# A change to a kernel

A Trainium2 kernel in raw Bass for eight cores. Each change is traced through the code before it is run; then its result is given, and at the end why.

## The inputs

From the reference program:

~~~python
kernel_name = 'mk_flamingo_gated_d4_seqx_r8_5a6b1c'
~~~

The reference program's inputs, by name, type and shape, before any split over the cores:

~~~text
x: float32 [8, 56, 256]
ctx_2048: float32 [8, 1500, 256]
mask_BxS2_ik0: int32 [8, 1500]
mask_BxS2_bf1: bool [8, 1500]
g_xattn: float32 [4]
g_ffn: float32 [4]
L0_xattn_Wq: float32 [256, 256]
L0_xattn_bq: float32 [256]
L0_xattn_Wk: float32 [256, 256]
L0_xattn_bk: float32 [256]
L0_xattn_Wv: float32 [256, 256]
L0_xattn_bv: float32 [256]
L0_xattn_Wo: float32 [256, 256]
L0_xattn_bo: float32 [256]
L0_xattn_ln_gamma: float32 [256]
L0_xattn_ln_beta: float32 [256]
L0_xattn_residual_scale: float32 []
L0_ffn_w_gate_router: float32 [8, 256]
L0_ffn_w_gate_proj: float32 [8, 96, 256]
L0_ffn_w_up_proj: float32 [8, 96, 256]
L0_ffn_w_down_proj: float32 [8, 256, 96]
L1_xattn_Wq: float32 [256, 256]
L1_xattn_Wk: float32 [256, 64]
L1_xattn_Wv: float32 [256, 64]
L1_xattn_Wo: float32 [256, 256]
L1_ffn_gate_w: float32 [32, 256]
L1_ffn_Wg: float32 [32, 96, 256]
L1_ffn_Wu: float32 [32, 96, 256]
L1_ffn_Wd: float32 [32, 256, 96]
L2_xattn_Wq: float32 [256, 256]
L2_xattn_Wg: float32 [256, 256]
L2_xattn_bg: float32 [256]
L2_xattn_Wkv: float32 [512, 256]
L2_xattn_Wo: float32 [256, 256]
L2_ffn_W_router: float32 [256, 8]
L2_ffn_We_gate: float32 [8, 256, 176]
L2_ffn_We_up: float32 [8, 256, 176]
L2_ffn_We_down: float32 [8, 176, 256]
L2_ffn_Ws_gate: float32 [256, 352]
L2_ffn_Ws_up: float32 [256, 352]
L2_ffn_Ws_down: float32 [352, 256]
L3_xattn_Wq: float32 [256, 256]
L3_xattn_bq: float32 [256]
L3_xattn_Wkv: float32 [256, 512]
L3_xattn_bkv: float32 [512]
L3_xattn_Wp: float32 [256, 256]
L3_xattn_bp: float32 [256]
L3_ffn_wa: float32 [256, 16]
L3_ffn_rg: float32 [16, 256, 128]
L3_ffn_rgb: float32 [16, 128]
L3_ffn_rw1: float32 [16, 256, 128]
L3_ffn_rb1: float32 [16, 128]
L3_ffn_rw2: float32 [16, 128, 256]
L3_ffn_rb2: float32 [16, 256]
L3_ffn_sg: float32 [2, 256, 128]
L3_ffn_sgb: float32 [2, 128]
L3_ffn_sw1: float32 [2, 256, 128]
L3_ffn_sb1: float32 [2, 128]
L3_ffn_sw2: float32 [2, 128, 256]
L3_ffn_sb2: float32 [2, 256]
~~~

## The kernel

This version passes the check below. Parts that the changes do not touch are left out, as marked.

~~~python
import math
import numpy as np
import concourse.bass as bass
from concourse import mybir
from contextlib import ExitStack
FP32 = mybir.dt.float32
BF16 = mybir.dt.bfloat16
U32 = mybir.dt.uint32
I32 = mybir.dt.int32
U8 = mybir.dt.uint8
U16 = mybir.dt.uint16
I16 = mybir.dt.int16
# ... lines 13 to 17 left out
B, S, D = 8, 56, 256
TP = 64
P2 = 2 * TP
T = 1500
KP, KN = 125, 12
KC = 500
H, HD = 16, 16
# ... lines 25 to 31 left out
class Program:
    def __init__(self, nc, dram, out):
        self.nc, self.dram, self.out = nc, dram, out
        self.kept, self.region = ExitStack(), None
        self.dve_steps = self.tables = 0
    def sb(self, name, shape, dt=FP32):
        return (self.region or self.kept).enter_context(self.nc.sbuf_tensor(name, shape, dt))
    def sem(self, name):
        return self.kept.enter_context(self.nc.semaphore(name))
    def link(self, instruction):
# ... lines 42 to 47 stand in the diff
        self.nc.scalar.activation(self.table_trials[0:1, at:at + 1], self.half_mask[0:1, 0:1], function)
class Scratch:
    def __init__(self, P, name):
        self.P, self.name, self.stack = P, name, ExitStack()
    def sb(self, name, shape, dt=FP32):
        return self.stack.enter_context(self.P.nc.sbuf_tensor(f"{self.name}_{name}", shape, dt))
    def free(self):
        self.stack.close()
class Setup:
    def __init__(self, P):
        self.P = P
        P.x, P.xn = P.sb("x", [P2, D]), P.sb("xn", [P2, D])
        P.xnT = P.sb("xnT", [128, KT, P2])
        P.norm_stats, P.norm_mean_var = P.sb("norm_stats", [P2, 6]), P.sb("norm_mean_var", [P2, 2])
        P.norm_var_eps, P.norm_sd, P.norm_rstd = P.sb("norm_var_eps", [P2, 1]), P.sb("norm_sd", [P2, 1]), P.sb("norm_rstd", [P2, 1])
        P.ident, P.pair_sum = P.sb("ident", [128, 128]), P.sb("pair_sum", [128, 128])
        P.ident16 = P.sb("ident16", [128, 128], BF16)
        P.consts = P.sb("consts", [128, 4 + 32 + 2])
        P.head_mask, P.iota, P.half_mask = P.consts[:, 0:4], P.consts[:, 4:36], P.consts[:, 36:38]
        P.table_trials = P.sb("table_trials", [1, 32])
        self.raw = P.sb("raw_gates", [128, 9])
        P.gates = P.sb("gates", [128, 9])
        P.x_loaded, P.consts_loaded = P.sem("x_loaded"), P.sem("consts_loaded")
        P.ident16_ready, P.gates_done = P.sem("ident16_ready"), P.sem("gates_done")
        P.ctx_loaded = P.sem("ctx_loaded")
        P.x_done, P.dve_step = P.sem("x_done"), P.sem("dve_step")
        P.norm_var, P.norm_std, P.norm_xn = P.sem("norm_var"), P.sem("norm_std"), P.sem("norm_xn")
        P.norm_turned, P.xnT_ready = P.sem("norm_turned"), P.sem("xnT_ready")
    def sync(self, sp):
        P = self.P
# ... lines 78 to 84 left out
        P = self.P
        act.wait_ge(P.consts_loaded, 4 * 16)
        P.nc.scalar.activation(P.gates[:, 0:8], self.raw[:, 0:8], ACT.Tanh).then_inc(P.gates_done, 1)
    def vector(self, dve):
        P, nc = self.P, self.P.nc
        dve.wait_ge(P.consts_loaded, 4 * 16)
        nc.vector.tensor_scalar(P.gates[:, 8:9], self.raw[:, 8:9], 0.0, 0.3, ALU.max, ALU.min)
        nc.vector.tensor_copy(P.ident16[:], P.ident[:]).then_inc(P.ident16_ready, 1)
        dve.wait_ge(P.gates_done, 1)
        dve.wait_ge(P.x_loaded, 16)
# ... lines 95 to 102 stand in the diff
        dve.wait_ge(P.x_done, n)
        P.link(nc.vector.bn_stats(P.norm_stats[:], P.x[:]))
        P.link(nc.vector.bn_aggr(P.norm_mean_var[:], P.norm_stats[:]))
        nc.vector.tensor_scalar(P.norm_var_eps[:], P.norm_mean_var[:, 1:2], EPS_LN, None, ALU.add).then_inc(P.norm_var, 1)
        dve.wait_ge(P.norm_std, n)
        P.link(nc.vector.reciprocal(P.norm_rstd[:], P.norm_sd[:]))
        nc.vector.tensor_scalar(P.xn[:], P.x[:], P.norm_mean_var[:, 0:1], P.norm_rstd[:], ALU.subtract, ALU.mult).then_inc(P.norm_xn, 1)
        dve.wait_ge(P.norm_turned, n)
        nc.vector.tensor_copy(P.xnT[:, 0, :], self.turned[0]).then_inc(P.xnT_ready, 1)
    def scalar(self, act, next_function):
        self.root(act, next_function)
        self.copy(act)
    def root(self, act, next_function):
        P, nc, n = self.P, self.P.nc, self.n
        P.load_table(ACT.Sqrt)
        act.wait_ge(P.norm_var, n)
        nc.scalar.activation(P.norm_sd[:], P.norm_var_eps[:], ACT.Sqrt).then_inc(P.norm_std, 1)
        P.load_table(next_function)
    def copy(self, act):
        P, nc, n = self.P, self.P.nc, self.n
        act.wait_ge(P.norm_turned, n)
# ... lines 124 to 133 stand in the diff
        last.then_inc(P.norm_turned, 1)
class Weights:
    SHARED, EARLY_RING, LATE_RING = 4, 9, 7
    W_IN, W_DOWN = 2 * KT * 256, 2 * D
    def __init__(self, P, early_pairs):
        self.P, self.early_pairs = P, early_pairs
        P.weights = self
        self.early = [self.slot(r) for r in range(self.SHARED)]
        self.late = list(self.early)
        P.w_loaded = [P.sem(f"w_loaded{r}") for r in range(self.EARLY_RING)]
        P.up_done, P.down_done = P.sem("up_done"), P.sem("down_done")
    def slot(self, r):
        sb = self.P.sb
# ... lines 147 to 149 left out
    def allocate_late(self, keys, x3):
        shaped = lambda w_in, w_down: (w_in.rearrange("p (t c n) -> p t c n", t=2, c=KT), w_down.rearrange("p (t d) -> p t d", t=2))
        self.keys, self.x3 = keys, x3
        self.late.append(shaped(keys.wkv[:].rearrange("p c n -> p (c n)"), keys.bkv[:]))
        for r in range(2):
            at, end = r * (self.W_IN + self.W_DOWN), (r + 1) * (self.W_IN + self.W_DOWN)
            self.late.append(shaped(x3.early_free[:, at:at + self.W_IN], x3.early_free[:, at + self.W_IN:end]))
    def buffers(self, g):
        r, _ = self.place(g)
# ... lines 159 to 164 left out
    def sync(self, sp, ffn):
        P = self.P
        for i in range(ffn.n // 2):
            g, F = ffn.first + i, ffn.F
            r, _ = self.place(g)
            through = g - self.EARLY_RING + 1
            if g >= self.early_pairs:
                through = max(self.early_pairs, g - self.LATE_RING + 1)
                if r == self.SHARED:
                    sp.wait_ge(self.keys.row_ready, 1)
# ... lines 175 to 177 left out
            wait(sp, P.down_done, through)
            w_in, w_down = self.buffers(g)
# ... lines 180 to 192 stand in the diff
            self.b_in, self.b_down = sb("b_in", [n, 2 * F]), sb("b_down", [n, D])
        if k == 0:
            P.ffn_loaded = P.sem("ffn_loaded")
            P.router_done, P.logits_ready, P.exp_ready = P.sem("router_done"), P.sem("logits_ready"), P.sem("exp_ready")
            P.act_done, P.h_done, P.turn_done, P.hT_done = P.sem("act_done"), P.sem("h_done"), P.sem("turn_done"), P.sem("hT_done")
            P.acc_ready, P.comb_done = P.sem("acc_ready"), P.sem("comb_done")
            P.wT_wanted, P.wT_done, P.wT_ready = P.sem("wT_wanted"), P.sem("wT_done"), P.sem("wT_ready")
        if k == 0:
            P.act_g, P.h, P.hT, P.acc = P.sb("act_g", [P2, 2, 128]), P.sb("h", [P2, 2, 128]), P.sb("hT", [128, 2, P2]), P.sb("acc", [P2, D])
            P.route = P.sb("route", [P2, 4, 32])
            P.top, P.top_at, P.top_at_f = P.sb("top", [P2, 8]), P.sb("top_at", [P2, 8], U32), P.sb("top_at_f", [P2, 8])
            P.share, P.row_sums = P.sb("share", [P2, 2]), P.sb("row_sums", [P2, 3])
            P.w_blk, P.w_pair, P.w_blkT = P.sb("w_blk", [P2, 32]), P.sb("w_pair", [P2, 16]), P.sb("w_blkT", [32, P2])
        self.act_g, self.h, self.hT, self.acc = P.act_g[:, :, 0:F], P.h[:, :, 0:F], P.hT[0:F], P.acc
        self.logits, self.probs, self.tmp, self.w_e = (P.route[:, r, 0:E] for r in range(4))
        self.top, self.top_at, self.top_at_f, self.share = P.top, P.top_at, P.top_at_f, P.share
        self.rowmax, self.rowsum, self.rowinv = (P.row_sums[:, r:r + 1] for r in range(3))
        self.w_blk, self.w_pair, self.w_blkT = P.w_blk[:, 0:n], P.w_pair[:, 0:n // 2], P.w_blkT[0:n]
        self.up_ps = [P.ps[:, b, 0:2 * F] for b in self.UP_BANKS]
        self.turn_ps = [P.ps[0:F, 2 + b, 0:P2] for b in range(2)]
        self.acc_ps, self.comb_ps = P.ps[:, 4, 0:D], P.ps[:, 5, 0:D]
        self.logits_ps, self.wT_ps = P.ps[:, 6, 0:E], P.ps[0:n, 6, 128:128 + P2]
    def early_loads(self, sp):
        P, k = self.P, self.k
# ... lines 217 to 220 left out
    def tensor(self, pe):
        P, nc, F, k = self.P, self.P.nc, self.F, self.k
# ... lines 223 to 227 left out
        def up(i):
            g = self.first + i
            r, lap = P.weights.place(g)
            w_in, _ = P.weights.buffers(g)
            pe.wait_ge(P.w_loaded[r], 32 * lap)
            wait(pe, P.h_done, g - self.UP_RING + 1)
            for c in range(KT):
                for t in range(2):
                    last = nc.tensor.matmul(self.up_ps[i % self.UP_RING][t * TP:(t + 1) * TP], P.xnT[:, c, t * TP:(t + 1) * TP], w_in[:, t, c, 0:2 * F],
                                            start=(c == 0), stop=(c == KT - 1 and not self.biased))
            if self.biased:
                for t in range(2):
                    e = 2 * i + t
                    last = nc.tensor.matmul(self.up_ps[i % self.UP_RING][t * TP:(t + 1) * TP], P.ident[0:self.n, e:e + 1].broadcast_to([self.n, TP]),
# ... lines 242 to 248 left out
        def down(i):
            g = self.first + i
            pe.wait_ge(P.hT_done, g + 1)
            _, w_down = P.weights.buffers(g)
            for t in range(2):
                last = nc.tensor.matmul(self.acc_ps[t * TP:(t + 1) * TP], self.hT[:, i % 2, t * TP:(t + 1) * TP], w_down[0:F, t, :],
# ... lines 255 to 262 stand in the diff
                pe.wait_ge(P.wT_ready, 1)
                nc.tensor.matmul(self.acc_ps[0:TP], self.w_blkT[:, 0:TP], self.b_down[:], start=True, stop=False)
            if 0 <= i - self.LEAD < self.n // 2:
# ... lines 266 to 271 stand in the diff
        P, nc, F, k = self.P, self.P.nc, self.F, self.k
        gate_function = ACT.Gelu if self.biased else ACT.Silu
        self.norm.scalar(act, ACT.Sigmoid if self.routing == "sigmoid" else ACT.Exp)
# ... lines 275 to 297 left out
    def vector(self, dve):
        P, nc, E, k, link = self.P, self.P.nc, self.E, self.k, self.P.link
# ... lines 300 to 315 left out
        nc.vector.scalar_tensor_tensor(P.x[:], delta, P.gates[:, 4 + k:5 + k], P.x[:], ALU.mult, ALU.add).then_inc(P.x_done, 1)
    def route(self, dve):
        P, nc, E, k, link = self.P, self.P.nc, self.E, self.k, self.P.link
# ... lines 319 to 373 left out
class Xattn0:
    HH, HQ, VW, NB, RING = 8, 4, 32, 4, 3
    def __init__(self, P):
        self.P = P
        self.norm = Norm(P, 0)
        sb, sem = lambda name, *a: P.sb("x0_" + name, *a), lambda name: P.sem("x0_" + name)
        self.wq, self.wk, self.wv = sb("wq", [128, KT, D]), sb("wk", [128, KT, D]), sb("wv", [128, KT, D + 64])
        self.wo, self.den_pick = sb("wo", [128, self.NB, D]), sb("den_pick", [128, 128])
        self.bq, self.bk = sb("bq", [128, 2]), sb("bk", [128, 2])
        self.bv, self.bo, self.gamma, self.beta = (sb(n, [128, D]) for n in ("bv", "bo", "gamma", "beta"))
        self.mask_i = sb("mask_i", [KP, KN], I32)
        self.loaded, self.wk_loaded = sem("loaded"), sem("wk_loaded")
        self.q_done, self.q_ready, self.proj_done = sem("q_done"), sem("q_ready"), sem("proj_done")
        self.keys_taken, self.values_taken = sem("keys_taken"), sem("values_taken")
        self.qblk_ready, self.scale_ready, self.v_fill = sem("qblk_ready"), sem("scale_ready"), sem("v_fill")
        self.score_done, self.clip_done, self.exp_done, self.pv_done = sem("score_done"), sem("clip_done"), sem("exp_done"), sem("pv_done")
        self.num_done, self.den_done, self.taken, self.o_done = sem("num_done"), sem("den_done"), sem("taken"), sem("o_done")
        self.var_ready, self.std_ready = sem("var_ready"), sem("std_ready")
        self.score_ps = [P.ps[:, 3 + 2 * p:5 + 2 * p, :] for p in range(2)]
        self.out_ps = P.ps[:, 7, :]
    N_LOADS = 11
    def allocate(self):
        P = self.P
        s = Scratch(P, "x0")
        self.keep, self.escale, self.ebias = (s.sb(n, [KP, KN]) for n in ("keep", "escale", "ebias"))
# ... lines 399 to 424 left out
    def tensor(self, pe, next_layer):
        P, nc = self.P, self.P.nc
        pe.wait_ge(self.wk_loaded, 2 * 16)
        pe.wait_ge(P.ctx_loaded, 16)
        for u in range(6 + KN):
# ... lines 430 to 434 left out
            bank = P.ps[:, u % self.RING, :]
            if u < 6:
                h, c3 = u // 3, u % 3
# ... lines 438 to 445 left out
            last.then_inc(self.proj_done, 1)
# ... lines 447 to 454 left out
        def weigh(n):
            pe.wait_ge(self.exp_done, n + 1)
            for head in range(H):
                g, k = head % self.NB, head // self.NB
                h, r, a = head // self.HH, head // self.HQ % 2, head % self.HQ
                last = nc.tensor.matmul(self.out_ps[self.VW * g:self.VW * (g + 1), k * S:(k + 1) * S], self.v[:, n, head, :],
                                        self.probs[n % 2][:, r, h * self.HQ + a, :], start=(n == 0), stop=(n == KN - 1),
# ... lines 462 to 465 left out
        pe.wait_ge(self.values_taken, KN)
        pe.wait_ge(self.v_fill, 2)
        scores(0)
# ... lines 469 to 475 stand in the diff
        next_layer.project(pe, 0)
        pe.wait_ge(self.taken, 1)
        for k in range(self.NB):
            for t in range(2):
                last = nc.tensor.matmul(P.ps[t * TP:(t + 1) * TP, 0, 0:D], self.oT[:, k, :], self.wo[:, k, :], start=(k == 0), stop=(k == self.NB - 1))
# ... lines 481 to 484 left out
        P, nc = self.P, self.P.nc
# ... lines 486 to 491 left out
        P, nc = self.P, self.P.nc
# ... lines 493 to 501 left out
    def scalar(self, act, next_layer):
        P, nc = self.P, self.P.nc
        self.norm.root(act, ACT.Exp)
        act.wait_ge(self.wk_loaded, 2 * 16)
        for u in range(6):
            h, c3 = u // 3, u % 3
            act.wait_ge(self.proj_done, u + 1)
# ... lines 509 to 527 left out
    def vector(self, dve, next_layer):
        P, nc, link = self.P, self.P.nc, self.P.link
# ... lines 530 to 535 left out
        nc.vector.tensor_scalar(self.ebias[:], self.keep[:], -1.0, 50.0, ALU.add, ALU.mult).then_inc(self.scale_ready, 1)
        for u in range(6, 6 + KN):
            dve.wait_ge(self.proj_done, u + 1)
            bank = P.ps[0:KP, u % self.RING, :]
            nc.vector.tensor_tensor(self.v[:, u - 6, :, 0:HD], bank[:, 0:D].rearrange("p (h e) -> p h e", e=HD),
                                    self.bv[0:KP, :].rearrange("p (h e) -> p h e", e=HD), ALU.add).then_inc(self.values_taken, 1)
            nc.vector.tensor_copy(next_layer.v[:, u - 6, :, 0:HD], bank[:, D:D + 64].rearrange("p (g e) -> p g e", e=HD)).then_inc(next_layer.v_taken, 1)
# ... lines 543 to 548 left out
        dve.wait_ge(self.pv_done, KN)
# ... lines 550 to 561 left out
        link(nc.vector.tensor_tensor(delta[:], P.ps[:, 0, 0:D], self.bo[:], ALU.add))
# ... lines 563 to 565 left out
        nc.vector.tensor_scalar(self.var_eps[:], self.mean_var[:, 1:2], EPS_LN, None, ALU.add).then_inc(self.var_ready, 1)
# ... lines 567 to 570 left out
        link(nc.vector.tensor_tensor(delta[:], delta[:], self.beta[:], ALU.add))
        nc.vector.scalar_tensor_tensor(P.x[:], delta[:], P.gates[:, 0:1], P.x[:], ALU.mult, ALU.add).then_inc(P.x_done, 1)
class Xattn1:
    G, HG, GD, VW, MASKED, HIDDEN = 4, 4, 64, 32, -2.0 ** 100, -80.0
    PAIRS = 8
    THIRDS = 3
    WQ = 4 * S
# ... lines 578 to 589 stand in the diff
        self.proj_done, self.proj_taken, self.mask_ready, self.v_fill = sem("proj_done"), sem("proj_taken"), sem("mask_ready"), sem("v_fill")
        self.v_taken, self.q_done, self.q_taken = sem("v_taken"), sem("q_done"), sem("q_taken")
        self.first_done, self.max_done, self.pick_cleared, self.pick_ready = sem("first_done"), sem("max_done"), sem("pick_cleared"), sem("pick_ready")
        self.shift_done, self.shifted = sem("shift_done"), sem("shifted")
        self.score_done, self.exp_done, self.pv_done = sem("score_done"), sem("exp_done"), sem("pv_done")
        self.num_done, self.den_done, self.out_taken, self.o_done = sem("num_done"), sem("den_done"), sem("out_taken"), sem("o_done")
        self.shift_ps, self.out_ps, self.den_ps = P.ps[:, 6, 0:2 * P2], P.ps[:, 7, 0:self.WQ], P.ps[:, 7, 256:256 + self.WQ]
    def allocate_values(self):
        self.v = self.P.sb("x1_v", [KP, KN, self.G, self.VW])
    def allocate(self):
        P = self.P
        s = Scratch(P, "x1")
        self.qx, self.qx_shifted = s.sb("qx", [128, self.HG * TP]), s.sb("qx_shifted", [128, self.HG * TP])
        self.largest, self.pick = s.sb("largest", [P2, 2, self.THIRDS, self.G]), s.sb("pick", [P2, 2, 128])
        self.probs = [s.sb(f"probs{p}", [KP, self.G, self.WQ]) for p in range(2)]
        self.num, self.rden = s.sb("num", [128, self.WQ]), s.sb("rden", [128, self.WQ])
        self.oT = s.sb("oT", [128, self.HG, TP])
        s.free()
    def early_loads(self, sp):
# ... lines 609 to 615 stand in the diff
    def project(self, pe, c3):
        P, nc = self.P, self.P.nc
        if c3 == 0:
            pe.wait_ge(self.loaded, 16 * self.N_LOADS)
            pe.wait_ge(self.mask_ready, 1)
# ... lines 621 to 627 stand in the diff
        nc.scalar.activation(self.kx[:, c3 * KC:(c3 + 1) * KC], P.ps[:, 1 + c3, 0:KC], ACT.Copy).then_inc(self.proj_taken, 1)
# ... lines 629 to 635 stand in the diff
        nc = self.P.nc
        nc.gpsimd.memset(self.v[:, :, :, HD:], 0.0).then_inc(self.v_fill, 1)
# ... lines 638 to 647 left out
    def bank(self, u):
        slot, k = u // 2 % 4, u % 2
        return self.P.ps[:, 2 * slot + k, 0:KC]
    def tensor(self, pe):
        P, nc = self.P, self.P.nc
        self.norm.tensor(pe)
        pe.wait_ge(self.proj_taken, self.THIRDS)
        for a in range(self.HG):
# ... lines 656 to 673 stand in the diff
            wait(pe, self.exp_done, u - 2)
            for k in range(2):
# ... lines 676 to 680 left out
        def weigh(n):
            pe.wait_ge(self.exp_done, 2 * n + 2)
            for g in range(self.G):
                last = nc.tensor.matmul(self.out_ps[self.VW * g:self.VW * (g + 1), :], self.v[:, n, g, :], self.probs[n % 2][:, g, :],
                                        start=(n == 0), stop=(n == KN - 1), skip_group_check=True)
            last.then_inc(self.pv_done, 1)
        pe.wait_ge(self.v_taken, KN)
# ... lines 688 to 690 left out
        for n in range(KN):
            for u in (2 * n + 2, 2 * n + 3):
# ... lines 693 to 700 stand in the diff
                last = nc.tensor.matmul(P.ps[t * TP:(t + 1) * TP, 0, 0:D], self.oT[:, a, :], self.wo[:, a, :], start=(a == 0), stop=(a == self.HG - 1))
        last.then_inc(self.o_done, 1)
    def scalar(self, act):
        P, nc = self.P, self.P.nc
        self.norm.scalar(act, ACT.Exp)
        act.wait_ge(self.mask_ready, 1)
        for u in range(2 * KN):
# ... lines 708 to 712 left out
    def vector(self, dve):
        P, nc, link = self.P, self.P.nc, self.P.link
        self.norm.vector(dve)
# ... lines 716 to 718 left out
        nc.vector.scalar_tensor_tensor(self.qx[:], P.ps[:, 5, 0:self.HG * TP], 0.25, self.q_rows[:], ALU.mult, ALU.add).then_inc(self.q_taken, 1)
        dve.wait_ge(self.pick_cleared, 2)
        for v in range(self.THIRDS * self.G):
            g, c3, t = 2 * v % self.G, 2 * v // self.G % self.THIRDS, 2 * v // self.G // self.THIRDS
            dve.wait_ge(self.first_done, 2 * v + 2)
            nc.vector.tensor_reduce(self.largest[:, t, c3, g:g + 2], P.ps[:, 2 * (v % 4):2 * (v % 4) + 2, 0:KC], X_AXIS, ALU.max).then_inc(self.max_done, 1)
        dve.wait_ge(self.max_done, self.THIRDS * self.G)
# ... lines 726 to 728 left out
        nc.vector.tensor_tensor(self.qx_shifted[:], self.qx[:], self.shift_ps, ALU.add).then_inc(self.shifted, 1)
        dve.wait_ge(self.pv_done, KN)
# ... lines 731 to 736 left out
        nc.vector.scalar_tensor_tensor(P.x[:], P.ps[:, 0, 0:D], P.gates[:, 1:2], P.x[:], ALU.mult, ALU.add).then_inc(P.x_done, 1)
class Xattn2:
    RING = 3
# ... lines 740 to 746 stand in the diff
        self.loaded = sem("loaded")
        self.q_done, self.q_low, self.q_exp, self.gate_done, self.gate_ready = (sem(n) for n in ("q_done", "q_low", "q_exp", "gate_done", "gate_ready"))
        self.kv_done, self.low_done, self.relu_done, self.exp_done = (sem(n) for n in ("kv_done", "low_done", "relu_done", "exp_done"))
        self.fk_done, self.v_done, self.sum_done, self.sum_read = (sem(n) for n in ("fk_done", "v_done", "sum_done", "sum_read"))
        self.fq_ready, self.out_done, self.out_read, self.o_done = (sem(n) for n in ("fq_ready", "out_done", "out_read", "o_done"))
        self.sum_ps = [P.ps[:, 3 + h, :] for h in range(2)]
        self.k_ps, self.v_ps = [P.ps[0:KP, b, 0:D] for b in (0, 1)], [P.ps[0:KP, b, 0:D] for b in (2, 7)]
        self.q_ps, self.gate_ps = (P.ps[:, b, 0:2 * TP].rearrange("p (h t) -> p h t", h=2) for b in (5, 6))
        self.out_ps = P.ps[:, 5, 0:4 * TP].rearrange("p (h w t) -> p h w t", h=2, w=2)
    def allocate(self):
        P = self.P
# ... lines 758 to 764 left out
    def early_loads(self, sp):
        dram = self.P.dram
        for name, t in (("wkv", self.wkv), ("wq", self.wq), ("wg", self.wg), ("wo", self.wo)):
            sp.dma_start(t[:], dram[f"x2_{name}"].rearrange("(c p) n -> p c n", p=128)).then_inc(self.loaded, 16)
        sp.dma_start(self.bg[:], dram["x2_bg"]).then_inc(self.loaded, 16)
# ... lines 770 to 775 stand in the diff
            wait(pe, self.v_done, n - 1)
            wait(pe, self.low_done, n - 1)
            for c in range(KT):
                for w, bank in enumerate((self.k_ps, self.v_ps)):
                    last = nc.tensor.matmul(bank[n % 2], P.ctxT[:, c, n * KP:(n + 1) * KP], self.wkv[:, c, w * D:(w + 1) * D],
                                            start=(c == 0), stop=(c == KT - 1))
            last.then_inc(self.kv_done, 1)
        def summarise(n):
            pe.wait_ge(self.fk_done, n + 1)
            for h in range(2):
                last = nc.tensor.matmul(self.sum_ps[h][:, 0:129], self.fk[n % self.RING][:, h * 128:(h + 1) * 128], self.vx[n % self.RING][:, h, :],
                                        start=(n == 0), stop=(n == KN - 1))
            last.then_inc(self.sum_done, 1)
        project(0)
        self.norm.tensor(pe)
        for bank, weights, done in ((self.q_ps, self.wq, self.q_done), (self.gate_ps, self.wg, self.gate_done)):
            for h in range(2):
                for c in range(KT):
                    last = nc.tensor.matmul(bank[:, h, :], weights[:, c, h * 128:(h + 1) * 128], P.xnT[:, c, 0:TP], start=(c == 0), stop=(c == KT - 1))
            last.then_inc(done, 1)
        for n in range(1, KN):
# ... lines 797 to 810 stand in the diff
                last = nc.tensor.matmul(P.ps[t * TP:(t + 1) * TP, 0, 0:D], self.oT[:, h, :], self.wo[:, h, :], start=(h == 0), stop=(h == 1))
        last.then_inc(self.o_done, 1)
    def scalar(self, act):
        P, nc = self.P, self.P.nc
        act.wait_ge(P.x_done, 5)
        self.norm.scalar(act, ACT.Exp)
        act.wait_ge(self.q_low, 1)
        nc.scalar.activation(self.eq[:], self.lq[:], ACT.Exp).then_inc(self.q_exp, 1)
        for n in range(KN):
# ... lines 820 to 830 left out
    def vector(self, dve):
        P, nc, link = self.P, self.P.nc, self.P.link
# ... lines 833 to 839 left out
        nc.vector.tensor_tensor(self.fq[:], self.fq[:], self.eq[:], ALU.add).then_inc(self.fq_ready, 1)
        def features(n):
# ... lines 842 to 845 left out
            nc.vector.tensor_tensor(self.fk[r][:], self.pos[r][:], self.ek[r][:], ALU.add).then_inc(self.fk_done, 1)
# ... lines 847 to 857 left out
        dve.wait_ge(self.sum_done, KN)
# ... lines 859 to 870 left out
        nc.vector.scalar_tensor_tensor(P.x[:], P.ps[:, 0, 0:D], P.gates[:, 2:3], P.x[:], ALU.mult, ALU.add).then_inc(P.x_done, 1)
class Queries3:
# ... lines 873 to 875 left out
    def __init__(self, P):
        self.P = P
        self.norm = Norm(P, 6)
        sb, sem = lambda name, *a: P.sb("q3_" + name, *a), lambda name: P.sem("q3_" + name)
        self.wq, self.bq, self.pair_mask = sb("wq", [128, KT, D]), sb("bq", [128, D]), sb("pair_mask", [self.ROWS, P2])
        self.loaded = sem("loaded")
        self.q_done, self.parts_done, self.turned, self.qS_ready = sem("q_done"), sem("parts_done"), sem("turned"), sem("qS_ready")
        self.q_ps, self.turn_ps = P.ps[:, 6, 0:D], P.ps[0:self.ROWS, 7, :].bitcast(BF16)
    def allocate(self):
        P = self.P
        sb = lambda name, *a: P.sb("q3_" + name, *a)
# ... lines 887 to 895 left out
    def tensor(self, pe):
        P, nc = self.P, self.P.nc
        pe.wait_ge(P.xnT_ready, 2 * self.norm.n)
# ... lines 899 to 903 left out
        P, nc = self.P, self.P.nc
# ... lines 905 to 912 left out
        P, nc, link = self.P, self.P.nc, self.P.link
# ... lines 914 to 929 left out
    def spread(self, dve):
        P, nc = self.P, self.P.nc
        dve.wait_ge(self.turned, 1)
        nc.vector.tensor_tensor(self.qS[:], self.turn_ps.rearrange("p (n t) -> p n t", t=P2),
                                self.pair_mask[:].unsqueeze(1).broadcast_to([self.ROWS, self.PAIRS, P2]), ALU.mult).then_inc(self.qS_ready, 1)
class Keys3:
# ... lines 936 to 942 left out
    def __init__(self, P, queries):
        self.P, self.queries = P, queries
        sb, sem = lambda name, *a: P.sb("k3_" + name, *a), lambda name: P.sem("k3_" + name)
        self.wkv, self.bkv = sb("wkv", [128, KT, 2 * D]), sb("bkv", [128, 2 * D])
        self.v_scale = sb("v_scale", [128, 2])
        self.row = sb("row", [KP, D])
        self.kT_dram = P.nc.dram_tensor("k_parts", (3, D, B * T), BF16).ap()
        self.loaded = sem("loaded")
        self.ctx_in = [sem(f"ctx_in{r}") for r in range(self.CTX_RING)]
        self.marked, self.seeded, self.kv_done, self.kv_taken = sem("marked"), sem("seeded"), sem("kv_done"), sem("kv_taken")
        self.scale_done, self.steps_done, self.khat_done = sem("scale_done"), sem("steps_done"), sem("khat_done")
        self.turn_done, self.part0_done, self.rest_done = sem("turn_done"), sem("part0_done"), sem("rest_done")
        self.part1_done, self.part2_done, self.stored = sem("part1_done"), sem("part2_done"), [sem(f"stored{x}") for x in range(3)]
        self.vmax_turned, self.diag_done, self.row_done, self.row_ready = sem("vmax_turned"), sem("diag_done"), sem("row_done"), sem("row_ready")
        self.kv_ps = [P.ps[0:KP, 2 * r:2 * r + 2, :] for r in range(self.PAIR_RING)]
        self.turn_ps = P.ps[:, 6:8, 0:self.WIDTH]
        self.vscale_ps = P.ps[:, 4, :]
# ... lines 960 to 963 left out
        P = self.P
# ... lines 965 to 976 left out
        self.ones = s.sb("ones", [128, KP])
# ... lines 978 to 1005 left out
        P, nc = self.P, self.P.nc
# ... lines 1007 to 1061 left out
    def scalar(self, act):
        P, nc = self.P, self.P.nc
        def seed(q):
            wait(act, self.kv_taken, q - self.PAIR_RING + 1)
            nc.scalar.activation(self.kv_ps[q % self.PAIR_RING], self.bkv[0:KP].unsqueeze(1).broadcast_to([KP, 2, 2 * D]), ACT.Copy).then_inc(self.seeded, 1)
# ... lines 1067 to 1109 left out
        P, nc = self.P, self.P.nc
# ... lines 1111 to 1124 left out
        P, nc, link = self.P, self.P.nc, self.P.link
# ... lines 1126 to 1169 left out
class Xattn3:
    PAIRS = H // 2
    CHUNK = 1000
# ... lines 1173 to 1176 left out
    K_SLOTS, SLOT = 9, 2
# ... lines 1178 to 1180 left out
    def __init__(self, P, queries, keys):
        self.P, self.queries, self.keys = P, queries, keys
        sb, sem = lambda name, *a: P.sb("x3_" + name, *a), lambda name: P.sem("x3_" + name)
        self.wp, self.bp = sb("wp", [128, KT, D]), sb("bp", [128, D])
        self.loaded = sem("loaded")
        self.v_scaled, self.v8_done = sem("v_scaled"), sem("v8_done")
        self.k_loaded = [sem(f"k_loaded{r}") for r in range(self.K_SLOTS)]
        self.first_done, self.max_done, self.bias_ready = sem("first_done"), sem("max_done"), sem("bias_ready")
        self.score_done, self.exp_done = sem("score_done"), sem("exp_done")
        self.turn_done, self.copied, self.pv_done = sem("turn_done"), sem("copied"), sem("pv_done")
        self.out_taken, self.out_turned, self.o_ready, self.o_turned, self.oT_ready, self.o_done = (
            sem(n) for n in ("out_taken", "out_turned", "o_ready", "o_turned", "oT_ready", "o_done"))
        self.score_ps = [P.ps[:, 2 + 2 * r:4 + 2 * r, 0:KC] for r in range(2)]
        self.turn_ps = P.ps[0:KP, 6, :].bitcast(BF16).rearrange("p (n t) -> p n t", t=P2)
        self.turned_steps = P.ps[0:KP, 6, :].bitcast(U16).rearrange("p (n a t) -> p n a t", a=2, t=TP)
        self.out_ps = P.ps[:, 7, 0:4 * 2 * S].rearrange("p (b t) -> p b t", b=4)
    def allocate_maxima(self):
        sb = lambda name, *a: self.P.sb("x3_" + name, *a)
        self.largest, self.bias, self.m = sb("largest", [P2, 2, 2 * self.NC]), sb("bias", [P2, 2]), sb("m", [P2, 1])
    def allocate(self):
        P, keys = self.P, self.keys
# ... lines 1202 to 1225 left out
    def sync(self, sp):
        for x in range(3):
            sp.wait_ge(self.keys.stored[x], 16 * self.keys.SLABS)
        sp.wait_ge(self.keys.row_ready, 1)
# ... lines 1230 to 1232 left out
    def load(self, sp, u):
        r = u % self.K_SLOTS
        p, c = divmod(u * self.SLOT, self.NC)
        for x in range(3):
            sp.dma_start(self.kS[r][x * 2 * HD:(x + 1) * 2 * HD, :],
                         self.keys.kT_dram[x, p * 2 * HD:(p + 1) * 2 * HD, c * self.CHUNK:(c + self.SLOT) * self.CHUNK]).then_inc(self.k_loaded[r], 16)
    def sync_first(self, sp):
        sp.wait_ge(self.keys.kv_done, B * KN)
        sp.wait_ge(self.keys.steps_done, self.keys.SLABS)
        needed = -(-self.FIRST_SLOTS * self.SLOT * self.CHUNK // self.keys.ROWS)
        for x in range(3):
            sp.wait_ge(self.keys.stored[x], 16 * needed)
        for u in range(self.FIRST_SLOTS):
            self.load(sp, u)
    def tensor(self, pe):
        P, nc = self.P, self.P.nc
        pe.wait_ge(self.loaded, 16 * self.N_LOADS)
        pe.wait_ge(self.queries.qS_ready, 1)
        pe.wait_ge(self.keys.row_ready, 1)
        def scores(bank, g, k):
            slot, at = self.kS[g // self.SLOT % self.K_SLOTS], g % self.SLOT * self.CHUNK + k * KC
            return nc.tensor.matmul(bank, self.queries.qS[:, g // self.NC, :], slot[:, at:at + KC], start=True, stop=True)
        def first(g, k):
# ... lines 1256 to 1258 left out
            wait(pe, self.max_done, 2 * g + k - (3 if g <= self.NC else 1))
            scores(self.first_bank(g, k), g, k).then_inc(self.first_done, 1)
        def second(g):
            wait(pe, self.exp_done, g - 1)
            if g == 0:
                pe.wait_ge(self.max_done, 2 * self.NC)
# ... lines 1265 to 1317 left out
        P, nc = self.P, self.P.nc
# ... lines 1319 to 1335 left out
    def gpsimd(self, pool):
        P, nc = self.P, self.P.nc
        pool.wait_ge(self.keys.row_ready, 1)
# ... lines 1339 to 1344 left out
    def vector(self, dve):
        P, nc, link = self.P, self.P.nc, self.P.link
        def first(g):
            p, c = divmod(g, self.NC)
            for k in range(2):
                dve.wait_ge(self.first_done, 2 * g + k + 1)
                nc.vector.tensor_reduce(self.largest[:, p % 2, 2 * c + k:2 * c + k + 1], self.first_bank(g, k), X_AXIS, ALU.max).then_inc(self.max_done, 1)
            if c == self.NC - 1:
                dve.wait_ge(self.max_done, 2 * g + 2)
# ... lines 1354 to 1356 left out
                nc.vector.tensor_scalar(self.bias[:, p % 2:p % 2 + 1], self.m[:], math.log(255.0), None, ALU.add).then_inc(self.bias_ready, 1)
# ... lines 1358 to 1367 left out
        dve.wait_ge(self.keys.row_ready, 1)
# ... lines 1369 to 1402 left out
        nc.vector.scalar_tensor_tensor(P.x[:], self.delta[:], P.gates[:, 3:4], P.x[:], ALU.mult, ALU.add).then_inc(P.x_done, 1)
def build_program(nc, dram, out):
    P = Program(nc, dram, out)
    with P.kept:
        P.ps = P.kept.enter_context(nc.psum_tensor("banks", [128, 8, BANK], FP32))
# ... lines 1408 to 1414 left out
        keys = Keys3(P, queries)
# ... lines 1416 to 1431 left out
        P.region = None
        stored = P.sem("stored")
        with nc.Block() as block:
            @block.sync
            def _(sp):
# ... lines 1437 to 1451 left out
            def _(pe):
# ... lines 1453 to 1462 left out
            def _(act):
# ... lines 1464 to 1474 left out
            def _(dve):
# ... lines 1476 to 1482 left out
                keys.vector(dve)
# ... lines 1484 to 1486 left out
            def _(pool):
# ... lines 1488 to 1490 left out
                keys.gpsimd(pool)
                x3.gpsimd(pool)
def laid_out(i, core):
    i = {k: np.asarray(v) for k, v in i.items()}
    d = {}
    p = np.arange(128)
    def rows(a, n=128):
# ... lines 1498 to 1503 stand in the diff
    tile[0:S] = i["x"][core]
    d["x"] = np.concatenate([tile, tile])
    ctx = i["ctx_2048"].transpose(0, 2, 1)
    d["own_ctxT"] = ctx[core]
    d["all_ctxT"] = ctx.reshape(B, KT, 128, 2, T // 2).transpose(0, 3, 2, 1, 4).reshape(2 * B, 128, KT * T // 2)
    d["ident"] = np.eye(128, dtype=np.float32)
    d["pair_sum"] = (p[:, None] % TP == p[None] % TP).astype(np.float32)
    head_mask = (p[:, None] // HD % 4 == np.arange(4)[None]).astype(np.float32)
    iota = np.broadcast_to(np.arange(32, dtype=np.float32), (128, 32))
    half_mask = (p[:, None] // TP == np.arange(2)[None]).astype(np.float32)
    d["consts"] = np.concatenate([head_mask, iota, half_mask], 1)
    d["raw_gates"] = np.concatenate([rows(i["g_xattn"]), rows(i["g_ffn"]), rows(i["L0_xattn_residual_scale"])], 1)
    for n, s in (("wq", "Wq"), ("wk", "Wk"), ("wv", "Wv")):
        d[f"x0_{n}"] = i[f"L0_xattn_{s}"].T
    wo = np.zeros((4, 32, 4, D), np.float32)
    wo[:, 0:HD] = i["L0_xattn_Wo"].T.reshape(4, 4, HD, D).transpose(1, 2, 0, 3)
    d["x0_wo"] = wo.reshape(128, 4, D)
    d["den_pick"] = (p[:, None] == p[None] // 32 * 32 + HD).astype(np.float32)
# ... lines 1522 to 1525 left out
    def gate_up(g, u):
        e, _, f = g.shape
        a = np.stack([g, u], 2).reshape(e // 2, 2, KT, 128, 2 * f)
        return a.transpose(0, 3, 1, 2, 4)
    def pairs(a):
        e, f, _ = a.shape
# ... lines 1532 to 1552 left out
    d["f3_b_in"] = np.concatenate([both("rgb", "sgb"), both("rb1", "sb1")], 1)
    d["f3_b_down"] = both("rb2", "sb2")
    wq = np.zeros((D, 4, 4, 32), np.float32)
    wq[..., 0:HD] = i["L1_xattn_Wq"].reshape(D, 4, 4, HD).transpose(0, 2, 1, 3)
    d["x1_wq"] = wq.reshape(D, 4 * 128)
    wk = np.zeros((D, 4, 32), np.float32)
    wk[..., 0:HD] = i["L1_xattn_Wk"].reshape(D, 4, HD)
    d["x1_wk"], d["x1_wv"] = wk.reshape(D, 128), i["L1_xattn_Wv"]
    wo = np.zeros((4, 32, 4, D), np.float32)
    wo[:, 0:HD] = i["L1_xattn_Wo"].reshape(4, 4, HD, D).transpose(0, 2, 1, 3)
    d["x1_wo"] = wo.reshape(128, 4, D)
    mask = i["mask_BxS2_bf1"][core].view(np.uint8)
    d["mask1"], d["mask1_keys"] = mask.reshape(1, T), mask.reshape(KN, KP).T
    slope = (np.float32(2.0 ** -0.5) ** np.arange(1, H + 1, dtype=np.float32)).astype(np.float32).reshape(4, 4, 1)
    q_rows = np.zeros((4, 32, 4, TP), np.float32)
    q_rows[:, HD] = slope
# ... lines 1569 to 1578 stand in the diff
    d["x3_wq"], d["x3_wp"], d["x3_wkv"] = i["L3_xattn_Wq"], i["L3_xattn_Wp"], i["L3_xattn_Wkv"]
    d["x3_bq"], d["x3_bp"], d["x3_bkv"] = rows(i["L3_xattn_bq"]), rows(i["L3_xattn_bp"]), rows(i["L3_xattn_bkv"])
    r = np.arange(3 * 2 * HD)
    d["pair_mask"] = (r[:, None] % (2 * HD) // HD == p[None] // TP).astype(np.float32)
    return {k: np.ascontiguousarray(v) for k, v in d.items()}
def kernel(**inputs):
# ... lines 1585 to 1588 left out
    dram = {k: nc.dram_tensor("in_" + k, a.shape, mybir.dt.from_np(a.dtype), kind="ExternalInput").ap() for k, a in arrays[0].items()}
# ... lines 1590 to 1592 left out
    return np.stack([got.results[core]["out"] for core in range(N_CORES)])
~~~

## The check

Each version is built for the chip and then run in the instruction-level simulator with its race detector on. The run must end, and the outputs must be finite and agree with the reference within bounds. A version can fail by a data race, a semaphore race, a deadlock, NaN or inf, wrong values, a read of memory that it has not written, or a refusal by the build. The simulator fills memory that was never written with NaN and refuses most reads of bytes that still belong to an earlier tile. The race detector takes semaphore waits and drains, with what follows from them, as order. Queue order serves between TensorE's matmuls and transposes, except in the row-tile case below; on another engine it does not order a compute instruction's write after an earlier compute instruction's read, whatever the distance. It also counts as data races, when nothing orders them, two engines on one PSUM bank and 32-partition quadrant, reads included; two matmuls from different row tiles of one tiling mode into one bank and quadrant; and two Pool instructions in which different Q7 cores both read or both write the same 16 partitions, the cores being counted from each operand's start partition. A wait on an engine's compute instruction covers its earlier compute instructions. Most reads of SBUF or PSUM bytes last written under another tensor's name are refused, padding included.

## Change 1, to the kernel above

~~~diff
--- before.py
+++ after.py
@@ -42,6 +42,9 @@
         self.dve_steps += 1
         instruction.then_inc(self.dve_step, 1)
         self.nc.vector.wait_ge(self.dve_step, self.dve_steps)
+    def keep_busy(self, n, bank):
+        for _ in range(n):
+            self.nc.tensor.matmul(self.ps[:, bank, :], self.ident16[:], self.ident16[:].unsqueeze(1).broadcast_to([128, 4, 128]), start=True, stop=True)
     def load_table(self, function):
         at = self.tables
         self.tables += 1
@@ -95,8 +98,8 @@
         nc.vector.tensor_scalar(P.x[:], P.x[:], 0.0, None, ALU.add).then_inc(P.x_done, 1)
         dve.wait_ge(P.x_done, 1)
 class Norm:
-    def __init__(self, P, stage):
-        self.P, self.n = P, stage + 1
+    def __init__(self, P, stage, bridge=(0, 0, None)):
+        self.P, self.n, self.bridge = P, stage + 1, bridge
         self.turned = [P.ps[:, 7 - c, 0:P2] for c in range(KT)]
     def vector(self, dve):
         P, nc, n = self.P, self.P.nc, self.n
@@ -124,10 +127,12 @@
         nc.scalar.activation(P.xnT[:, 1, :], self.turned[1], ACT.Copy).then_inc(P.xnT_ready, 1)
     def tensor(self, pe):
         self.turn(pe)
+        self.P.keep_busy(self.bridge[1], self.bridge[2])
         pe.wait_ge(self.P.xnT_ready, 2 * self.n)
     def turn(self, pe):
         P, nc, n = self.P, self.P.nc, self.n
         pe.wait_ge(P.consts_loaded, 4 * 16)
+        P.keep_busy(self.bridge[0], self.bridge[2])
         pe.wait_ge(P.norm_xn, n)
         for c in range(KT):
             last = nc.tensor.transpose(self.turned[c], P.xn[:, c * 128:(c + 1) * 128], P.ident[:])
@@ -180,13 +185,15 @@
             sp.dma_start(w_in[:, :, :, 0:2 * F], P.dram[f"f{ffn.k}_w_in"][i]).then_inc(P.w_loaded[r], 16)
             sp.dma_start(w_down[0:F], P.dram[f"f{ffn.k}_w_down"][i]).then_inc(P.w_loaded[r], 16)
 class Ffn:
-    UP_BANKS, LEAD = (0, 1, 7, 5), 2
+    UP_BANKS, LEAD = (0, 1, 7, 5), 3
+    BRIDGES, ROUTE_BRIDGE = ((6, 2, 5), (10, 2, 3), (10, 2, 3), (12, 3, 3)), 4
     UP_RING = len(UP_BANKS)
+    LATE_WEIGHTS = 9
     def __init__(self, P, k, first, E, n, F, routing, per, biased=False):
         self.P, self.k, self.first, self.E, self.n, self.F = P, k, first, E, n, F
         self.routing, self.per, self.biased = routing, per, biased
         self.stage = 2 * k + 1
-        self.norm = Norm(P, self.stage)
+        self.norm = Norm(P, self.stage, self.BRIDGES[k])
         sb = lambda name, shape, dt=FP32: P.sb(f"f{k}_{name}", shape, dt)
         self.router_w = sb("router_w", [128, KT, E])
         if biased:
@@ -255,8 +262,12 @@
                                         start=(i == 0 and not (self.biased and t == 0)), stop=(i == self.n // 2 - 1))
             last.then_inc(P.down_done, 1)
         for i in range(self.n // 2 + self.LEAD + 1):
+            if k == 1 and self.LATE_WEIGHTS <= i < self.n // 2:
+                P.keep_busy(3, 6)
             if i < self.n // 2:
                 up(i)
+            if i == self.LEAD and not self.biased:
+                P.keep_busy(self.ROUTE_BRIDGE, 3)
             if i == 1 and self.biased:
                 pe.wait_ge(P.wT_wanted, 1)
                 nc.tensor.transpose(self.wT_ps, self.w_blk[:], P.ident[:]).then_inc(P.wT_done, 1)
@@ -266,6 +277,7 @@
                 turn(i - self.LEAD)
             if i > self.LEAD:
                 down(i - self.LEAD - 1)
+        P.keep_busy(2, 3)
         pe.wait_ge(P.acc_ready, k + 1)
         nc.tensor.matmul(self.comb_ps, P.pair_sum[:], self.acc[:], start=True, stop=True).then_inc(P.comb_done, 1)
     def scalar(self, act):
@@ -469,7 +481,10 @@
         for n in range(KN):
             if n + 1 < KN:
                 scores(n + 1)
+            if n >= KN // 2:
+                P.keep_busy(2, 1)
             weigh(n)
+        P.keep_busy(3, 1)
         pe.wait_ge(self.num_done, 1)
         nc.tensor.matmul(self.out_ps[:, 256:256 + self.NB * S], self.den_pick[:], self.num[:], start=True, stop=True, skip_group_check=True)\
             .then_inc(self.den_done, 1)
@@ -578,12 +593,12 @@
     N_LOADS = 8
     def __init__(self, P):
         self.P = P
-        self.norm = Norm(P, 2)
+        self.norm = Norm(P, 2, (10, 2, 0))
         sb, sem = lambda name, *a: P.sb("x1_" + name, *a), lambda name: P.sem("x1_" + name)
         self.wq, self.wk, self.wo = sb("wq", [128, KT, self.HG, 128]), sb("wk", [128, KT, 128]), sb("wo", [128, self.HG, D])
         self.q_rows = sb("q_rows", [128, self.HG * TP])
         self.keep, self.keep_keys = sb("keep", [1, T], U8), sb("keep_keys", [KP, KN], U8)
-        self.k_rows, self.k_pick = sb("k_rows", [3, T]), sb("k_pick", [3, 128])
+        self.k_rows, self.k_pick = sb("k_rows", [4, T], U16), sb("k_pick", [4, 128], U16)
         self.kx = sb("kx", [128, T])
         self.escale, self.ebias = sb("escale", [KP, KN]), sb("ebias", [KP, KN])
         self.loaded = sem("loaded")
@@ -609,7 +624,7 @@
         dram = self.P.dram
         sp.dma_start(self.wk[:], dram["x1_wk"].rearrange("(c p) n -> p c n", p=128)).then_inc(self.loaded, 16)
         sp.dma_start(self.wq[:], dram["x1_wq"].rearrange("(c p) (a n) -> p c a n", p=128, a=self.HG)).then_inc(self.loaded, 16)
-        for name, t in (("wo", self.wo[:]), ("q_rows", self.q_rows[:]), ("k_rows", self.k_rows[1:3, :]), ("k_pick", self.k_pick[:])):
+        for name, t in (("wo", self.wo[:]), ("q_rows", self.q_rows[:]), ("k_rows", self.k_rows[1:4, :]), ("k_pick", self.k_pick[:])):
             sp.dma_start(t, dram[f"x1_{name}"]).then_inc(self.loaded, 16)
         sp.dma_start(self.keep[:], dram["mask1"]).then_inc(self.loaded, 16)
         sp.dma_start(self.keep_keys[:], dram["mask1_keys"]).then_inc(self.loaded, 16)
@@ -621,7 +636,7 @@
         keys = slice(c3 * KC, (c3 + 1) * KC)
         for c in range(KT):
             nc.tensor.matmul(P.ps[:, 1 + c3, 0:KC], self.wk[:, c, :], P.ctxT[:, c, keys], start=(c == 0), stop=False)
-        nc.tensor.matmul(P.ps[:, 1 + c3, 0:KC], self.k_pick[:], self.k_rows[:, keys], start=False, stop=True).then_inc(self.proj_done, 1)
+        nc.tensor.matmul(P.ps[:, 1 + c3, 0:KC], self.k_pick[:].bitcast(BF16), self.k_rows[:, keys].bitcast(BF16), start=False, stop=True).then_inc(self.proj_done, 1)
     def take_projection(self, act, c3):
         P, nc = self.P, self.P.nc
         act.wait_ge(self.proj_done, c3 + 1)
@@ -629,7 +644,7 @@
     def vector_mask(self, dve):
         nc, link = self.P.nc, self.P.link
         dve.wait_ge(self.loaded, 16 * self.N_LOADS)
-        nc.vector.tensor_scalar(self.k_rows[0:1, :], self.keep[:], -self.MASKED, self.MASKED, ALU.mult, ALU.add)
+        nc.vector.tensor_scalar(self.k_rows[0:1, :].bitcast(BF16), self.keep[:], -self.MASKED, self.MASKED, ALU.mult, ALU.add)
         link(nc.vector.tensor_copy(self.escale[:], self.keep_keys[:]))
         nc.vector.tensor_scalar(self.ebias[:], self.escale[:], -1.0, -self.HIDDEN, ALU.add, ALU.mult).then_inc(self.mask_ready, 1)
     def gpsimd(self, pool):
@@ -656,18 +671,23 @@
             for c in range(KT):
                 last = nc.tensor.matmul(P.ps[:, 5, a * TP:(a + 1) * TP], self.wq[:, c, a, :], P.xnT[:, c, 0:TP], start=(c == 0), stop=(c == KT - 1))
         last.then_inc(self.q_done, 1)
+        P.keep_busy(2, 0)
         pe.wait_ge(self.q_taken, 1)
         for u in range(2 * self.THIRDS * self.G):
             g, c3, t = u % self.G, u // self.G % self.THIRDS, u // self.G // self.THIRDS
             rows = slice(g * 32, (g + 1) * 32)
             if u % 2 == 0:
                 wait(pe, self.max_done, u // 2 - 3)
+                P.keep_busy(3, 2 * (u // 2 % 4) + 1)
             nc.tensor.matmul(self.bank(u), self.qx[rows, t * P2:(t + 1) * P2], self.kx[rows, c3 * KC:(c3 + 1) * KC], start=True, stop=True).then_inc(self.first_done, 1)
+        pe.wait_ge(self.max_done, self.THIRDS * self.G - 3)
+        P.keep_busy(12, 0)
         pe.wait_ge(self.pick_ready, 1)
         pe.wait_ge(self.pick_cleared, 2)
         for t in range(2):
             last = nc.tensor.matmul(self.shift_ps[:, t * P2:(t + 1) * P2], self.pick[:, t, :], P.ident[:], start=True, stop=True)
         last.then_inc(self.shift_done, 1)
+        P.keep_busy(2, 0)
         pe.wait_ge(self.shifted, 1)
         def scores(u):
             n, half = divmod(u, 2)
@@ -693,8 +713,10 @@
                 if u < 2 * KN:
                     scores(u)
             weigh(n)
+        P.keep_busy(2, 1)
         pe.wait_ge(self.num_done, 1)
         nc.tensor.matmul(self.den_ps, self.den_pick[:], self.num[:], start=True, stop=True, skip_group_check=True).then_inc(self.den_done, 1)
+        P.keep_busy(8, 1)
         pe.wait_ge(self.out_taken, 1)
         for a in range(self.HG):
             for t in range(2):
@@ -740,7 +762,7 @@
     N_LOADS = 6
     def __init__(self, P):
         self.P = P
-        self.norm = Norm(P, 4)
+        self.norm = Norm(P, 4, (3, 2, 3))
         sb, sem = lambda name, *a: P.sb("x2_" + name, *a), lambda name: P.sem("x2_" + name)
         self.wq, self.wg, self.wo = (sb(n, [128, KT, D]) for n in ("wq", "wg", "wo"))
         self.wkv, self.bg, self.block_mask = sb("wkv", [128, KT, 2 * D]), sb("bg", [128, 2]), sb("block_mask", [128, 128])
@@ -770,6 +792,7 @@
         sp.dma_start(self.block_mask[:], dram["block_mask"]).then_inc(self.loaded, 16)
     def tensor(self, pe):
         P, nc = self.P, self.P.nc
+        P.keep_busy(2, 3)
         pe.wait_ge(P.x_done, 5)
         pe.wait_ge(self.loaded, 16 * self.N_LOADS)
         def project(n):
@@ -797,14 +820,17 @@
             project(n)
             if n >= 2:
                 summarise(n - 2)
+        P.keep_busy(4, 6)
         summarise(KN - 2)
         summarise(KN - 1)
+        P.keep_busy(4, 6)
         pe.wait_ge(self.sum_read, 1)
         pe.wait_ge(self.fq_ready, 1)
         for h in range(2):
             for at, w in enumerate((self.summary, self.ksum_blk)):
                 last = nc.tensor.matmul(self.out_ps[:, h, at, :], w[:, h, :], self.fq[:, h, :], start=True, stop=True)
         last.then_inc(self.out_done, 1)
+        P.keep_busy(8, 3)
         pe.wait_ge(self.out_read, 1)
         for h in range(2):
             for t in range(2):
@@ -1498,6 +1524,8 @@
         return np.broadcast_to(a.reshape(1, -1), (n, a.size))
     def halves(a):
         return a.reshape(2, 128).T
+    def as_bf16(a):
+        return (np.ascontiguousarray(a, np.float32).view(np.uint32) >> 16).astype(np.uint16)
     def tr(a):
         return a.transpose(0, 2, 1)
     tile = np.zeros((TP, D), np.float32)
@@ -1569,10 +1597,11 @@
     q_rows[:, HD + 1] = -slope * np.minimum(np.arange(TP), S - 1).astype(np.float32)
     q_rows[:, HD + 2] = 1
     d["x1_q_rows"] = q_rows.reshape(128, 4 * TP)
-    d["x1_k_rows"] = np.stack([np.arange(T, dtype=np.float32), np.ones(T, np.float32)])
-    k_pick = np.zeros((3, 4, 32), np.float32)
-    k_pick[0, :, HD + 2] = k_pick[1, :, HD] = k_pick[2, :, HD + 1] = k_pick[2, :, HD + 3] = 1
-    d["x1_k_pick"] = k_pick.reshape(3, 128)
+    at = np.arange(T)
+    d["x1_k_rows"] = as_bf16(np.stack([at // 8 * 8, at % 8, np.ones(T)]))
+    k_pick = np.zeros((4, 4, 32), np.float32)
+    k_pick[0, :, HD + 2] = k_pick[1, :, HD] = k_pick[2, :, HD] = k_pick[3, :, HD + 1] = k_pick[3, :, HD + 3] = 1
+    d["x1_k_pick"] = as_bf16(k_pick.reshape(4, 128))
     d["x2_wq"], d["x2_wg"], d["x2_wkv"], d["x2_wo"] = (i[f"L2_xattn_{s}"].T for s in ("Wq", "Wg", "Wkv", "Wo"))
     d["x2_bg"] = halves(i["L2_xattn_bg"])
     d["block_mask"] = (p[:, None] // HD == p[None] // HD).astype(np.float32)
~~~

### Trace

1. The diff, hunk by hunk.
- `keep_busy(n, bank)`: n bf16 matmuls, [128,128] by [128,4,128], into all 512 columns of a bank, `start=True`.
- `Norm`: a bridge before `norm_xn` and one before `xnT_ready`.
- `Ffn`: LEAD 2→3, bridges in banks 5/3/3/3, a route bridge in bank 3, 3 fillers in bank 6 for k == 1 and i ≥ 9, and 2 in bank 3 before `acc_ready`.
- `Xattn0`: fillers in bank 1.
- `Xattn1`: norm bridge in bank 0; `k_rows` [4,T] and `k_pick` [4,128] become U16 read as BF16; fillers in banks 0, 1, 2s+1; one extra `max_done` wait.
- `Xattn2`: fillers in banks 3 and 6.
- `laid_out`: `as_bf16`, with the key position split in two.

2. Is the filler legal? Its operands are both bf16, K=128, and its output is 512 fp32, exactly one 2 KiB bank, as the Trainium skill's PSUM page allows. The moving operand has 4·128 = 512 elements through a step of 0. A read may repeat. For default norms `keep_busy(0, None)` runs no trip, so `None` never indexes.

3. Who writes `ident16` before the first filler? DVE does in `Setup.vector`. The first filler is in `Xattn0.tensor` at n = 6, after `pe.wait_ge(self.values_taken, KN)`. That increment comes from a later DVE instruction, and the wait covers earlier ones. Ordered.

4. Xattn0, bank 1. Projections use u % 3. Bank 1's last use is u = 16, read by an add and then by a `tensor_copy` into `next_layer.v`. `values_taken` reaches 12 at u = 17's add, which follows both u = 16 reads. The final copy, of u = 17, reads bank 2. Scores use banks 3 to 6 and output bank 7. `next_layer.project(pe, 0)` later opens bank 1 with start. No open group is cleared.

5. Ffn0 bridge, bank 5, before `norm_xn`. Bank 5 was `score_ps[1]`; `weigh(11)` waited `exp_done` ≥ 12, so its readers are finished. The second bridge also writes bank 5 while DVE and ACT read turned banks 7 and 6. Disjoint. The route bridge goes to bank 3 at i = 3, before `turn(0)` and after `xnT_ready`. Could ACT still be reading Xattn1's third projection in bank 3? The place of that call is in left-out lines. If it is in `Xattn0.scalar`, the ffn's `norm_std` follows it and `norm_xn` closes it; the up matmuls already write bank 1 under the same order.

6. LEAD = 3. Trip 0: up(0). Trip 3: up(3), fillers, turn(0). Trip 4: up(4) on the bank of pair 0 waits `h_done` ≥ g−3, then turn(1), down(0). Does up(4) wait on something issued later? It needs h(0) only. With two `h` slots, h(i) needs turn(i−2), and turn(i−3) needs h(i−3), hence turn(i−5), issued earlier. If DVE copies hT(i−1) before h(i+1), turn(i−1) sits at trip i+2, behind up(i+2), which needs only h(i−2). No cycle. The last trip is n/2+3, running down(n/2−1); the range n/2+LEAD+1 includes it. The DVE loop itself is left out.

7. Do weight rings still turn? Loading g waits `down_done` ≥ g−8 in the early ring, max(`early_pairs`, g−6) in the late ring. Before up(g) the trips have issued down through g−5, a count of g−4. Both are met, the `early_pairs` floor by the downs of the earlier ffns, all issued by then. For the biased ffn, the wT transpose and the bias matmul opening `acc_ps[0:TP]` stay at i = 1, ahead of down(0) at i = 4.

8. Ffn ends: bank 3 before `acc_ready`. Bank 3 is `turn_ps[1]`; every down waited `hT_done` ≥ g+1, so its copies are over. Bank 6 fillers for k == 1 start at i = 9; `turn(5)` at trip 8 has waited for h of pair 5, and the logits in bank 6 are read during routing. The order of routing against h in DVE code is left out; weighting by route results makes it earlier.

9. Xattn1 bridge, bank 0: `up_ps[0]`, whose readers ended with `h_done`; DVE reads `comb_ps` in bank 5. After the q matmuls in bank 5, fillers go to bank 0. Closed.

10. First pass: at even u the fillers go to bank 2(v%4)+1, v = u//2. v = 0: bank 1, after `proj_taken` ≥ 3. v = 1: bank 3, likewise. v = 2: bank 5, q rows, after `q_taken`. v = 3: bank 7, turned half, after `xnT_ready`. v = 4: `max_done` ≥ 1, so v = 0 has been read. v = 11: ≥ 8, so v = 7 has been read. The odd u then overwrites the filler.

11. Are the filler (full array) and that K=32 matmul a row-tile collision? The check names different row tiles of one tiling mode. The filler uses all rows, a different mode from the 32-row tiles, so queue order serves. Row tiles of neighbouring g go to different banks (2s and 2s+1).

12. The new wait is `max_done` ≥ 12−3 = 9, meaning v = 0..8 have been read. v = 8 uses slot 0, banks 0 and 1. Bank 0 is then free; v = 9..11 are in banks 2 to 7. All 24 first matmuls are already issued, so the wait is reachable. The fillers during `shifted` use bank 0 while DVE reads bank 6. After `weigh(11)`, `exp_done` ≥ 24, so bank 1 is free; the 8 later ones leave banks 7 and 0 alone. Ffn1's bridge in bank 3 is free for the same reason.

13. Key rows. `at // 8 * 8` reaches 1496 = 187·8, 8 significant bits, exact in bf16. `at % 8` and 1 are exact. The truncating shift loses nothing. Row 0 is 0 or −2^100, exact and finite. `k_pick` sends rows 1 and 2 to HD, so fp32 PSUM gets the same position; row 3 goes to HD+1 and HD+3, row 0 to HD+2, as before. DMA fills rows 1 to 3 ([3,T], U16 to U16), DVE fills row 0, and `project` waits `loaded` and `mask_ready`. That group's earlier matmuls are fp32; each instruction's own operands match in dtype.

14. Xattn2. Bank 3 before `x_done` is the old turn bank, free. The norm bridge in bank 3 precedes the first `summarise`. The 8 later ones in bank 3 follow `sum_read`. The sum groups in banks 3 and 4 are not cleared while open.

15. Bank 6 fillers after `project(11)`: bank 6 is `gate_ps`. Has its reader finished? `summarise(9)` waited `fk_done` ≥ 10, which follows `exp(9)` on ACT. If the gate read is before or early in the key loop, this covers it. If it comes after the loop, it would race. `Xattn2.scalar`'s remaining lines are left out, so this stays open.

16. Ffn2's bridge in bank 3 follows `sum_read`. Ffn3's follows Xattn3, whose score readers should be finished before its output; those lines are partly left out. SBUF shrinks, since `k_rows` halves in bytes.

17. No printed line shows a fault. The riskiest access is the bank 6 filler over `gate_ps`, closed only as far as `fk_done` reaches; the best-closed risk is bank 0 after `pe.wait_ge(self.max_done, self.THIRDS * self.G - 3)`. A pass is forecast, with a bank race as the alternative.

Verdict before the run: it passes the check (chance of passing: 77 in 100).

### Result

The version failed with a data race.

~~~text
PsumBankConflict: PSUM bank conflict (core 0): Activation READ(banks) and the earlier PE WRITE(banks) both use PSUM bank 6, partitions 0-31, and nothing orders them: the earlier instruction is PE instruction #822 and engine Activation is only synchronized with PE instructions through #816.
Prior Instruction I-1627 :  PE Matmult out=[dt.float32@banks_set+3072:[[4096, 128], [1, 512]]] in=[dt.bfloat16@ident16_set:[[128, 128], [0, 4], [1, 128]], dt.bfloat16@ident16_set:[[128, 128], [1, 128]]] start_tensor_calc=True stop_tensor_calc=True tile_size=(128, 128) tile_position=(0, 0) 
Current Instruction I-5530 : ACT Activation wait:S[x2_gate_done]>=1 out=[dt.float32@x2_gateT_set:[[128, 128], [1, 64]]] in=[dt.float32@banks_set+3072:[[4096, 128], [1, 64]], dt.float32@x2_bg_set:[[2, 128], [1, 1]], 1, 0] func=ActivationFunctionType.Sigmoid 
~~~

## Trying a fix

Step 15 left this race open. PE #822 is likely the last first-group filler in bank 6, #816 `project(11)`'s last matmul; I-5530 likely reads `gate_ps` after the key loop. Both groups need a closed bank: 5, since `fk_done` follows `fq_ready` on DVE. Banks 3 and 4 hold open sums.

~~~diff
--- before.py
+++ after.py
@@ -821,8 +821,8 @@
             if n >= 2:
                 summarise(n - 2)
-        P.keep_busy(4, 6)
+        P.keep_busy(4, 5)
         summarise(KN - 2)
         summarise(KN - 1)
-        P.keep_busy(4, 6)
+        P.keep_busy(4, 5)
         pe.wait_ge(self.sum_read, 1)
         pe.wait_ge(self.fq_ready, 1)
~~~

The eight fillers leave the gate's bank alone. Bank 5 held `q_ps`, whose readers likely finish before `fq_ready`; `summarise(9)` has already waited for a later DVE count. The output matmuls overwrite bank 5 afterwards in queue order, and no count or space changes. The risk is a fault in a later stage that this one hid, such as a bank 3 bridge around the last layers, whose readers are partly left out. Chance of passing: 85 in 100.

The patched version passed the check.

The run confirms that no order the check asks for is missing once both groups write bank 5; the patched version was not run on a chip. The patch cures the fault, keeps all eight fillers and adds no wait. The place of the gate read and the readers of `q_ps` were guessed at from left-out lines. Neither group was moved alone, so the need to move the second is not proven.

## Why change 1 failed

By the check and the Trainium skill's PSUM page, two engines on one bank and 32-partition quadrant need an order, reads included. Before the change, no printed TensorE line of `Xattn2` wrote bank 6 after the gate matmuls, so the Sigmoid could read late.

A chip would be harmed. The filler overwrites the gate sums, so a late Sigmoid reads filler output, and a simultaneous access raises `PSUM_COLLISION` with wrong read data.

The trace in hindsight. Step 15 found the right line and the right question, and rightly left it open. Step 17 went wrong in its weighing when it forecast a pass.

The forecast needed the gate read to stand before or early in the key loop, where `fk_done` covers it. Nothing printed supports such a place: the printed TensorE code has no wait on `gate_ready` before the filler, and the printed start of `Xattn2.scalar` goes from the `q_exp` activation straight to `for n in range(KN):`, with no Sigmoid before the loop. Exp and Sigmoid also sit in differently named table sets, so a Sigmoid placed after all the Exp work was the natural reading.

Step 17's "No printed line shows a fault" gave too little weight to a read that no printed wait closed. Step 13 holds on the values.

To carry over. When filler matmuls are added to a PSUM bank, find the last reader of that bank on every other engine and the TensorE wait that follows that read. If the printed code has no such wait, count the bank as still in use.
